# A change to a kernel

A Trainium2 kernel in raw Bass. Each change is traced through the code before it is run; then its result is given, and at the end why.

## The inputs

From the reference program:

~~~python
kernel_name = 'mk_adaln_d1_jaxref_r4_e2a5cf'
~~~

The reference program's inputs, by name, type and shape:

~~~text
L0_attn_hidden_states: float32 [4, 1024, 256]
L0_attn_Wq: float32 [1024, 256]
L0_attn_Wk: float32 [1024, 256]
L0_attn_Wv: float32 [1024, 256]
L0_attn_Wa: float32 [16, 256]
L0_attn_ba: float32 [16]
L0_attn_Wb: float32 [16, 256]
L0_attn_bb: float32 [16]
L0_attn_conv_q_w: float32 [1024, 1, 4]
L0_attn_conv_q_b: float32 [1024]
L0_attn_conv_k_w: float32 [1024, 1, 4]
L0_attn_conv_k_b: float32 [1024]
L0_attn_conv_v_w: float32 [1024, 1, 4]
L0_attn_conv_v_b: float32 [1024]
L0_attn_Wg: float32 [1024, 256]
L0_attn_bg: float32 [1024]
L0_attn_Wo: float32 [256, 1024]
L0_ffn_router_w: float32 [8, 256]
L0_ffn_w1: float32 [8, 512, 256]
L0_ffn_b1: float32 [8, 512]
L0_ffn_w2: float32 [8, 256, 512]
L0_ffn_b2: float32 [8, 256]
L0_c: float32 [4, 256]
L0_wmod: float32 [256, 1536]
~~~

## The kernel

This version passes the check below. Parts that the changes do not touch are left out, as marked.

~~~python
from contextlib import ExitStack
import concourse.bass as bass
from concourse import mybir
ALU = mybir.AluOpType
ACT = mybir.ActivationFunctionType
F32 = mybir.dt.float32
AX_X = mybir.AxisListType.X
P = 128
B, T, D = 4, 1024, 256
H, DH = 16, 64
C = H * DH
E, F = 8, 512
DC = D // P
M = C // P
FC = F // P
NT = T // P
G = 512
GH = T // G
GT = G // P
CLIP = 5.0
LN_EPS = 1e-5
# ... lines 22 to 28 stand in the diff
        def ps_in(stack):
            return lambda name, shape: stack.enter_context(nc.psum_tensor(name, shape, F32))
        def sem(name):
            return top.enter_context(nc.semaphore(name))
        sb = sb_in(top)
# ... lines 34 to 42 stand in the diff
        fmax = sb("fmax", [P, 1])
        flag = top.enter_context(nc.sbuf_tensor("flag", [P, 1], mybir.dt.int32))
        with ExitStack() as st:
            la, bt = sb_in(st)("log_alpha", [P, B * NT, H]), sb_in(st)("beta_tok", [P, B * NT, H])
            gate_logs(nc, sem, wab, bab_row, hT, la, bt)
            delta_fast(nc, sem, ident, wqkv, convp, tri_d, mask_d, hT, la, bt, ab_s, y_s, fmax)
        judge(nc, sem, fmax, flag)
        clipped = nc.values_load(flag[0:1, 0:1], min_val=0, max_val=1)
        with nc.If(clipped > 0):
# ... lines 52 to 68 stand in the diff
        wm = st.enter_context(nc.sbuf_tensor("wmod_sb", [P, DC, 6 * D], F32))
        absg = st.enter_context(nc.sbuf_tensor("gate_size", [P, 2 * B * D], F32))
        sgn = st.enter_context(nc.sbuf_tensor("gate_sign", [P, 2 * B * D], F32))
        raw = st.enter_context(nc.sbuf_tensor("gate_raw", [P, 2 * B * D], F32))
        ones = st.enter_context(nc.sbuf_tensor("ones_row", [P, P], F32))
# ... lines 74 to 77 left out
        def _(sp):
            sp.dma_start(c_sb[:], cT).then_inc(s_load, 16)
            sp.dma_start(wm[:], wmod).then_inc(s_load, 16)
            sp.dma_start(ident[:], ident_d).then_inc(s_load, 16)
# ... lines 82 to 87 stand in the diff
            nc.scalar.activation(sc[:], c_sb[:], ACT.Silu).then_inc(s_silu, 1)
        @block.vector
        def _(dve):
            nc.vector.memset(ones[:], 1.0).then_inc(s_v, 1)
            dve.wait_ge(s_v, 1)
            dve.wait_ge(s_silu, 1)
# ... lines 94 to 97 left out
            dve.wait_ge(s_col, 1)
            nc.vector.tensor_copy(modT[:], pm[:]).then_inc(s_v, 1)
            dve.wait_ge(s_v, 2)
            for part in (CA, CB):
                nc.vector.tensor_scalar(modT[:, 2 * part:2 * part + 2, :], modT[:, 2 * part:2 * part + 2, :], 1.0, None,
                                        ALU.add).then_inc(s_v, 1)
            dve.wait_ge(s_row, 1)
            nc.vector.tensor_copy(raw[:], pg[:].rearrange("p a d -> p (a d)")).then_inc(s_v, 1)
            dve.wait_ge(s_v, 5)
            nc.vector.tensor_scalar(sgn[:], raw[:], 0.0, 2.0, ALU.is_ge, ALU.mult).then_inc(s_v, 1)
            nc.vector.tensor_scalar(absg[:], raw[:], -1.0, None, ALU.mult).then_inc(s_v, 1)
            dve.wait_ge(s_v, 7)
            nc.vector.tensor_tensor(absg[:], absg[:], raw[:], ALU.max).then_inc(s_v, 1)
            nc.vector.tensor_scalar(sgn[:], sgn[:], -1.0, None, ALU.add).then_inc(s_v, 1)
# ... lines 112 to 119 stand in the diff
            pe.wait_ge(s_load, 80)
            pe.wait_ge(s_silu, 1)
            for j in range(12):
# ... lines 123 to 125 left out
            last.then_inc(s_col, 1)
# ... lines 127 to 133 left out
            last.then_inc(s_row, 1)
def norm_first(nc, sem, x, ident, modT, hT):
    s_x, s_st, s_ag, s_sq = sem("x_loaded"), sem("x_stats"), sem("x_moments"), sem("x_root")
    s_rs, s_n, s_t, s_e = sem("x_rstd"), sem("x_normed"), sem("x_turned"), sem("x_kept")
    with ExitStack() as st:
# ... lines 139 to 151 left out
        def _(act):
            act.wait_ge(s_ag, B * NT + 1)
            nc.scalar.activation(sd[:], mv[:, :, 1], ACT.Sqrt, bias=eps[:, 0:1]).then_inc(s_sq, 1)
        @block.vector
        def _(dve):
            nc.vector.memset(eps[:], LN_EPS).then_inc(s_ag, 1)
            dve.wait_ge(s_x, 16 * B)
            with dve.Fori(0, B * NT) as i:
                nc.vector.bn_stats(stats[:, bass.ds(i, 1), :], xs[:, bass.ds(i, 1), :]).then_inc(s_st, 1)
# ... lines 161 to 166 left out
            with dve.Fori(0, B * NT) as i:
                nc.vector.tensor_scalar(xs[:, bass.ds(i, 1), :], xs[:, bass.ds(i, 1), :], mv[:, bass.ds(i, 1), 0],
                                        rstd[:, bass.ds(i, 1)], ALU.subtract, ALU.mult).then_inc(s_n, 1)
# ... lines 170 to 188 left out
def gate_scalars(nc, sem, wab, bab, hT, ab_s):
    s_w, s_p, s_a, s_o = sem("ab_weights"), sem("ab_product"), sem("ab_sigmoid"), sem("ab_stored")
    with ExitStack() as st:
        w = st.enter_context(nc.sbuf_tensor("wab_sb", [P, DC, 2 * H], F32))
        bias = st.enter_context(nc.sbuf_tensor("bab_sb", [2 * H, 1], F32))
# ... lines 194 to 220 left out
def gate_logs(nc, sem, wab, bab_row, hT, la, bt):
    s_w, s_p, s_z, s_a, s_m = (sem("gl_weights"), sem("gl_product"), sem("gl_logits"), sem("gl_act"),
                               sem("gl_mins"))
    N = B * NT
    with ExitStack() as st:
        w = st.enter_context(nc.sbuf_tensor("gl_w", [P, DC, 2 * H], F32))
        bias = st.enter_context(nc.sbuf_tensor("gl_bias", [P, 2 * H], F32))
# ... lines 228 to 244 left out
        def _(dve):
            dve.wait_ge(s_w, 32)
            dve.wait_ge(s_p, 1)
            brow = bias[:].rearrange("p (a h) -> p a h", a=1).broadcast_to([P, N // 2, 2 * H])
            for i in range(2):
                nc.vector.tensor_tensor(z[:, i * N // 2:(i + 1) * N // 2, :], pz[:, i * N // 2:(i + 1) * N // 2, :],
                                        brow, ALU.add).then_inc(s_z, 1)
# ... lines 252 to 258 left out
        def _(act):
            act.wait_ge(s_z, 2)
            nc.scalar.activation(bt[:], z[:, :, H:2 * H], ACT.Sigmoid).then_inc(s_a, 1)
            nc.scalar.activation(az[:], z[:, :, 0:H], ACT.Abs).then_inc(s_a, 1)
            act.wait_ge(s_a, 2)
            nc.scalar.activation(az[:], az[:], ACT.Exp, scale=-1.0).then_inc(s_a, 1)
            act.wait_ge(s_a, 3)
            nc.scalar.activation(az[:], az[:], ACT.Ln, bias=1.0).then_inc(s_a, 1)
TRI64, TRI32, AFTER64, CHUNK0, CHUNK1 = range(5)
CH = 64
HB = 32
NCH = T // CH
NN = 2 * NT * 2
NG_K = 4
LIMIT = 4.99
def delta_fast(nc, sem, ident, wqkv, convp, tri_d, mask_d, hT, la, bt, ab_s, y_s, fmax):
    (s_turn, s_c, s_w, s_ar) = (sem("d_turn"), sem("d_const"), sem("d_weights"), sem("d_alpha_rows"))
    (s_proj, s_raw, s_tap, s_tp, s_silu) = (sem("d_proj"), sem("d_raw"), sem("d_taps"), sem("d_tap_part"),
# ... lines 277 to 283 left out
    (s_kk, s_T, s_kq, s_AT) = (sem("d_kk"), sem("d_T"), sem("d_kq"), sem("d_AT"))
    (s_x0, s_tq, s_sub, s_xt) = (sem("d_x_one"), sem("d_T_turned"), sem("d_subst"), sem("d_X_turned"))
    (s_p1, s_p1e, s_p2, s_p2e) = (sem("d_join1"), sem("d_join1_kept"), sem("d_join2"), sem("d_join2_kept"))
    (s_yk, s_yke, s_g, s_q) = (sem("d_yk"), sem("d_yk_kept"), sem("d_gamma_rows"), sem("d_q_decayed"))
    (s_U, s_Ue, s_S, s_Se, s_y, s_ye) = (sem("d_u"), sem("d_u_kept"), sem("d_s"), sem("d_s_kept"), sem("d_y"),
                                         sem("d_y_kept"))
# ... lines 290 to 296 stand in the diff
            return st.enter_context(nc.sbuf_tensor("d_" + name, [P, *shape], F32))
        tri = sb("tri", 5, P)
        msk = sb("msk", 2 * HB + CH)
# ... lines 300 to 310 stand in the diff
        R = [sb("R0", NN, DH), sb("R1", NN, DH)]
        KG = [sb("KG0", NN, DH), sb("KG1", NN, DH)]
        QA = [sb("QA0", NN, CH), sb("QA1", NN, CH)]
        ksq = KG[0]
        Lm_t = R[0]
# ... lines 316 to 329 stand in the diff
        zero = sb("zero", CH)
        msc = tap
        fm = sb("fm", 8)
        fone = sb("fone", 1)
        ps = st.enter_context(nc.psum_tensor("d_ps", [P, 8, G], F32))
        SA_, SB_, SC_, SD_ = ps[:, 0:2], ps[:, 2:4], ps[:, 4:6], ps[:, 6:8]
        def nview(pair, width):
            return pair.rearrange("p a (n c) -> p (a n) c", c=width)
        half = [slice(0, CH), slice(CH, P)]
# ... lines 339 to 342 left out
        def tile_heads(buf, rows, t8):
            return buf[rows].rearrange("p (b t h) c -> p b t (h c)", b=2, h=2)[:, :, t8, :]
        def wide(ap, n, width):
            return ap.rearrange("p (n a) -> p n a", a=1).broadcast_to([ap.shape[0], n, width])
        def mwide(ap, n):
# ... lines 348 to 365 stand in the diff
                                     ab_s[2 * m + h, 2 * bp + b2:2 * bp + b2 + 1, :].broadcast_to([DH, T])
                                     ).then_inc(s_ar, 16)
                sp.wait_ge(s_ye, 4 * (su + 1))
                for b2 in range(2):
                    sp.dma_start(y_s[2 * bp + b2, m], yT[:, b2, :]).then_inc(s_o, 16)
                sp.wait_ge(s_o, 32 * (su + 1))
                sp.wait_ge(s_end, su + 1)
# ... lines 373 to 396 stand in the diff
                                         ACT.Identity).then_inc(s_ktok, 1)
                act.wait_ge(s_sm, su + 1)
                nc.scalar.activation(ex4[:].rearrange("p a n -> p (a n)"), ps[:, 0, 0:4 * NN],
                                     ACT.Exp).then_inc(s_ex, 1)
                for i, (dst, pair) in enumerate(((Ed, SB_), (Eo, SC_))):
                    act.wait_ge(s_pd, su * 4 + (i + 1))
                    nc.scalar.activation(dst[:], nview(pair, HB), ACT.Exp).then_inc(s_ex, 1)
                for b2, pair in enumerate((SD_, SA_)):
                    act.wait_ge(s_pd, su * 4 + (b2 + 3))
                    for cp in range(2):
                        last = nc.scalar.activation(QA[cp][half[cp], b2 * 16:(b2 + 1) * 16, :],
                                                    nview(pair, CH)[half[cp]], ACT.Exp)
# ... lines 409 to 414 stand in the diff
                        rows = slice(cp * CH, cp * CH + HB)
                        last = nc.scalar.activation(Pp[rows, b2 * 16:(b2 + 1) * 16, :], nview(pair, HB)[rows, 0:16, :],
                                                    ACT.Identity)
                    last.then_inc(s_p1e, 1)
                for b2, pair in enumerate((SD_, SA_)):
                    act.wait_ge(s_p2, su * 2 + (b2 + 1))
                    for cp in range(2):
                        rows = slice(cp * CH, cp * CH + HB)
                        last = nc.scalar.activation(L[cp][rows, b2 * 16:(b2 + 1) * 16, HB:CH],
                                                    nview(pair, HB)[rows, 16:32, :], ACT.Identity, scale=-1.0)
                    last.then_inc(s_p2e, 1)
                for b2, pair in enumerate((SB_, SC_)):
                    act.wait_ge(s_yk, su * 2 + (b2 + 1))
                    for cp in range(2):
# ... lines 429 to 445 stand in the diff
            def body(bp, m, su):
                count = pool.compute_val(su + 1)
                pool.wait_ge(s_c, 32)
                pool.wait_ge(s_turn, count)
                nc.gpsimd.memset(X[:], 0.0).then_inc(s_x0, 1)
                count = pool.compute_val(su * 2 + 1)
                pool.wait_ge(s_c, 32)
                pool.wait_ge(s_x0, count)
                nc.gpsimd.memset(X[:].rearrange("p r c -> p (r c)")[:, 0:HB * HB:HB + 1], 1.0).then_inc(s_x0, 1)
                pool.wait_ge(s_sel, su * 2 + 2)
                nc.gpsimd.tensor_tensor(Lm_d[:], wide(lsu[:], NN, HB), mwide(mask_d32, NN), ALU.mult)
                nc.gpsimd.tensor_tensor(Lm_o[:], wide(lsu[:], NN, HB), mwide(mask_o32, NN), ALU.mult)
                nc.gpsimd.tensor_tensor(Lm_t[:], wide(lsu[:], NN, CH), mwide(mask_t64, NN), ALU.mult).then_inc(s_lm, 1)
                pool.wait_ge(s_ktok, su * 2 + 2)
                nc.gpsimd.tensor_tensor(ksq[:], ktok[:], ktok[:], ALU.mult).then_inc(s_ksq, 1)
                pool.wait_ge(s_ex, su * 5 + 5)
                nc.gpsimd.tensor_tensor(Ed[:], Ed[:], mwide(mask_d32, NN), ALU.mult).then_inc(s_em, 1)
                for cp in range(2):
                    pool.wait_ge(s_em, su * 3 + (cp + 1))
                    nc.gpsimd.tensor_tensor(QA[cp][half[cp]], QA[cp][half[cp]], mwide(mask_t64, NN)[half[cp]],
                                            ALU.mult).then_inc(s_em, 1)
                pool.wait_ge(s_em, su * 3 + 3)
                pool.wait_ge(s_n2, su + 1)
                for cp in range(2):
                    if cp:
                        pool.wait_ge(s_y0, su * 5 + 2)
                    nc.gpsimd.tensor_tensor(KG[cp][half[cp]], ktok[half[cp]], wide(ex4[half[cp], 1, :], NN, DH),
                                            ALU.mult).then_inc(s_y0, 1)
                    pool.wait_ge(s_y0, su * 5 + (2 * cp + 1))
                    rows = half[1 - cp]
                    nc.gpsimd.tensor_tensor(KG[cp][rows], wide(ex4[rows, 2 + cp, :], NN, DH),
                                            mwide(ident[:, rows], NN)[rows], ALU.mult).then_inc(s_y0, 1)
# ... lines 478 to 484 stand in the diff
                        pool.wait_ge(s_zt, su * 2 * NG_K + 2 * (g - 1))
                    nc.gpsimd.tensor_tensor(Z[g % 2][:], Ua[:], wide(kmax[:, :, g], NN, DH), ALU.mult).then_inc(s_z, 1)
            turns(pool, body)
        @block.vector
        def _(dve):
            dve.wait_ge(s_c, 32)
            nc.vector.memset(raw[:, :, 0:4], 0.0).then_inc(s_mx, 1)
            nc.vector.memset(zero[:], 0.0).then_inc(s_mx, 1)
            nc.vector.memset(L[0][HB:CH, :, 0:HB], 0.0).then_inc(s_mx, 1)
# ... lines 494 to 516 stand in the diff
                dve.wait_ge(s_rt, su + 1)
                nc.vector.tensor_scalar(rn[:], rt[:], NORM_EPS, None, ALU.max).then_inc(s_sc, 1)
                dve.wait_ge(s_sc, su * 5 + 1)
                nc.vector.reciprocal(rn[:], rn[:]).then_inc(s_sc, 1)
# ... lines 521 to 529 left out
                nc.vector.tensor_tensor(Ed[:], Ed[:], wide(cc[:], NN, HB), ALU.mult).then_inc(s_ec, 1)
                nc.vector.tensor_tensor(Eo[:], Eo[:], wide(cc[:], NN, HB), ALU.mult).then_inc(s_ec, 1)
                dve.wait_ge(s_ec, su * 2 + 2)
                for b2, pair in enumerate((SD_, SA_)):
                    dve.wait_ge(s_kk, su * 2 + (b2 + 1))
                    ns = slice(b2 * 16, (b2 + 1) * 16)
                    for q4 in range(4):
                        rows = slice(q4 * HB, (q4 + 1) * HB)
                        c0 = (q4 % 2) * HB
                        ins = nc.vector.tensor_tensor(by_head(Td[rows, ns, :]), hview(pair)[rows, :, :, c0:c0 + HB],
                                                      by_head(Ed[rows, ns, :]), ALU.mult)
                        if q4 % 2:
                            ins = nc.vector.tensor_tensor(by_head(To[rows, ns, :]), hview(pair)[rows, :, :, 0:HB],
                                                          by_head(Eo[rows, ns, :]), ALU.mult)
                    ins.then_inc(s_T, 1)
                dve.wait_ge(s_T, su * 2 + 2)
                nc.vector.transpose(Tq[:], Td[:].rearrange("p n s -> p s n")).then_inc(s_tq, 1)
                dve.wait_ge(s_em, su * 3 + 3)
                for b2, pair in enumerate((SD_, SA_)):
                    dve.wait_ge(s_kq, su * 2 + (b2 + 1))
                    ns = slice(b2 * 16, (b2 + 1) * 16)
                    for cp in range(2):
                        a = by_head(QA[cp][half[cp], ns, :])
                        ins = nc.vector.tensor_tensor(a, hview(pair)[half[cp]], a, ALU.mult)
                    ins.then_inc(s_AT, 1)
# ... lines 555 to 573 left out
                nc.vector.transpose(Xn[:].rearrange("p n c -> p c n"),
                                    X[:].rearrange("p r c -> p c r")).then_inc(s_xt, 1)
                for b2, pair in enumerate((SB_, SC_)):
                    dve.wait_ge(s_vt, su * 2 + (b2 + 1))
                    ns = slice(b2 * 16, (b2 + 1) * 16)
                    for cp in range(2):
                        ins = nc.vector.tensor_tensor(R[cp][half[cp], ns, :], nview(pair, DH)[half[cp]],
                                                      wide(brn[half[cp], ns], 16, DH), ALU.mult)
# ... lines 582 to 588 stand in the diff
                                                           arow[:, b2, c * CH:(c + 1) * CH], zero[:], 1.0,
                                                           ALU.mult, ALU.add)
                ins.then_inc(s_g, 1)
                dve.wait_ge(s_g, su + 1)
                for cp in range(2):
                    for h in range(2):
                        for b2 in range(2):
                            ins = nc.vector.tensor_tensor(
                                QA[cp][half[1 - cp], b2 * 16 + h:(b2 + 1) * 16:2, :],
                                qT[half[h], b2, :].rearrange("p (t a c) -> p t a c", a=2, c=CH)[:, :, cp, :],
                                grow[half[h], b2, :].rearrange("p (t a c) -> p t a c", a=2, c=CH)[:, :, cp, :],
                                ALU.mult)
                ins.then_inc(s_q, 1)
                dve.wait_ge(s_ktok, su * 2 + 2)
# ... lines 603 to 608 stand in the diff
                    dve.wait_ge(s_U, su * NCH + (c + 1))
# ... lines 610 to 620 stand in the diff
                    dve.wait_ge(s_zt, su * 2 * NG_K + (i + 1))
                    if i >= 2:
                        dve.wait_ge(s_r, su * 2 * NG_K + (i - 1))
                    for hf in range(2):
                        hs = slice(hf * G, (hf + 1) * G)
                        nc.vector.tensor_tensor_scan(
                            msc[:, i % 2, hs], arow[:, b2, hs], pair[:, hf, :],
                            0.0 if hf == 0 else msc[:, i % 2, G - 1:G], ALU.mult, ALU.add).then_inc(s_m, 1)
                        dve.wait_ge(s_m, su * 4 * NG_K + (2 * i + hf + 1))
# ... lines 630 to 633 left out
                nc.vector.tensor_tensor(fmax[:], fmax[:], fone[:], ALU.max).then_inc(s_end, 1)
            turns(dve, body)
            dve.wait_ge(s_end, TURNS)
# ... lines 637 to 655 stand in the diff
                        last = nc.tensor.transpose(nview(pair, P)[:, t8, :], kT[:, b2, t8 * P:(t8 + 1) * P],
# ... lines 657 to 663 stand in the diff
                last.then_inc(s_sm, 1)
                for a in range(2):
                    last = nc.tensor.matmul(SB_[:, a, :], tri[:, TRI32, :],
                                            Lm_d[:].rearrange("p n c -> p (n c)")[:, a * G:(a + 1) * G],
# ... lines 668 to 683 left out
                for b2, pair in enumerate((SB_, SC_)):
                    pe.wait_ge(s_silu, su * 6 + (5 + b2))
# ... lines 686 to 690 left out
                for other, order, s_done in ((kT, (SD_, SA_), s_kk), (qT, (SD_, SA_), s_kq)):
                    for b2, pair in enumerate(order):
                        freed, kept = (s_ex, su * 5 + (4 + b2)) if other is kT else (s_T, su * 2 + (b2 + 1))
                        count = pe.compute_val(kept)
                        pe.wait_ge(s_c, 32)
                        pe.wait_ge(freed, count)
                        for t8 in range(NT):
                            for h in range(2):
                                for cp in range(2):
                                    c = 2 * t8 + cp
                                    hr, cr = slice(h * DH, (h + 1) * DH), slice(cp * CH, (cp + 1) * CH)
                                    last = nc.tensor.matmul(hview(pair)[cr, t8, h, :],
                                                            kT[hr, b2, c * CH:(c + 1) * CH],
# ... lines 704 to 714 stand in the diff
                            last = nc.tensor.matmul(nview((SD_, SA_)[b2], HB)[lo, n % 16, :], To[hi, n, :],
                                                    L[cp][hi, n, HB:CH], start=True, stop=True)
                    last.then_inc(s_p1, 1)
                for b2 in range(2):
                    count = pe.compute_val(su * 2 + (b2 + 1))
                    pe.wait_ge(s_c, 32)
                    pe.wait_ge(s_p1e, count)
# ... lines 722 to 727 left out
                for b2, pair in enumerate((SB_, SC_)):
                    count, count1, count2 = (pe.compute_val(su * 2 + (b2 + 1)), pe.compute_val(su * 5 + 5),
                                             pe.compute_val(su * 2 + (b2 + 1)))
                    pe.wait_ge(s_c, 32)
                    pe.wait_ge(s_p2e, count)
                    pe.wait_ge(s_y0, count1)
# ... lines 734 to 753 left out
                for c in range(NCH):
                    cp = c % 2
                    if c:
                        pe.wait_ge(s_Se, su * (NCH - 1) + c)
# ... lines 758 to 784 left out
def judge(nc, sem, fmax, flag):
    s_v, s_g = sem("j_vector"), sem("j_all")
# ... lines 787 to 803 left out
def project(nc, sem, wqkv, convp, ones2, hT, qkv_s):
    s_w, s_p, s_raw, s_tap = sem("p_weights"), sem("p_product"), sem("p_raw"), sem("p_taps")
    s_silu, s_sq, s_nn, s_rt = sem("p_silu"), sem("p_square"), sem("p_norm2"), sem("p_norm")
    s_k, s_o, s_z = sem("p_kn"), sem("p_stored"), sem("p_zero")
    s_r, s_tick, s_st = sem("p_recip"), sem("p_tick"), sem("p_unit_stored")
    with ExitStack() as st:
        w = st.enter_context(nc.sbuf_tensor("wqkv_sb", [P, 2, 3, DC, P], F32))
        cw = st.enter_context(nc.sbuf_tensor("convp_sb", [P, 2, 3, 5], F32))
        raw = st.enter_context(nc.sbuf_tensor("raw", [P, 4 + T], F32))
        tap = st.enter_context(nc.sbuf_tensor("tap", [P, T], F32))
        res = st.enter_context(nc.sbuf_tensor("res", [P, 3, T], F32))
# ... lines 815 to 817 left out
        pp = st.enter_context(nc.psum_tensor("pp", [P, 2, T], F32))
# ... lines 819 to 846 left out
        def _(act):
            with act.Fori(0, M) as m:
                act.wait_ge(s_w, m * 32 + 32)
                for b in range(B):
                    for n in range(3):
# ... lines 852 to 859 left out
                        nc.scalar.activation(tap[:], pp[:, u % 2, :], ACT.Identity, bias=cw[:, 0, n, 4:5],
                                             scale=cw[:, 0, n, 3:4]).then_inc(s_raw, 1)
# ... lines 862 to 872 left out
        def _(dve):
            nc.vector.memset(raw[:, 0:4], 0.0).then_inc(s_z, 1)
            with dve.Fori(0, M) as m:
                dve.wait_ge(s_w, m * 32 + 32)
                for b in range(B):
                    for n in range(3):
                        u = 3 * b + n
                        dve.wait_ge(s_raw, 1 + m * (6 * B) + (2 * u + 2))
                        for i, k in enumerate((2, 1, 0)):
                            ins = nc.vector.scalar_tensor_tensor(
# ... lines 883 to 932 left out
def scan(nc, sem, ones2, qkv_s, ab_s, y_s):
# ... lines 934 to 936 left out
    s_ab, s_in, s_d, s_y, s_o = sem("s_ab"), sem("s_in"), sem("s_step"), sem("s_y"), sem("s_out")
    with ExitStack() as st:
        al = st.enter_context(nc.sbuf_tensor("alpha", [P, T], F32))
        be = st.enter_context(nc.sbuf_tensor("beta", [P, T], F32))
        S = st.enter_context(nc.sbuf_tensor("state", [P, HI, DH], F32))
        W = st.enter_context(nc.sbuf_tensor("outer", [P, HI, DH], F32))
        r = st.enter_context(nc.sbuf_tensor("seen", [P, HI], F32))
        u = st.enter_context(nc.sbuf_tensor("update", [P, HI], F32))
# ... lines 945 to 953 left out
        def _(pool):
# ... lines 955 to 960 left out
            with pool.Fori(0, NBK) as n:
# ... lines 962 to 975 left out
                for half in range(2):
                    for b in range(B):
                        pr = slice(half * 64 + b * H, half * 64 + (b + 1) * H)
                        pool.dma_start(y_s[b].rearrange("m (a j) t -> (m a) j t", a=2)
                                     [:, half * HI:(half + 1) * HI, bass.ds(n * TB, TB)], yb[pr]).then_inc(s_o, 16)
                pool.wait_ge(s_o, n * 128 + 128)
                pool.wait_ge(s_tick, 1 + n * 3 + 2)
                nc.gpsimd.tensor_tensor(tick[:], ones2[:, 0:8], ones2[:, 0:8], ALU.add).then_inc(s_tick, 1)
                pool.wait_ge(s_tick, 1 + n * 3 + 3)
                nc.gpsimd.tensor_tensor(tick2[:], ones2[:, 0:8], ones2[:, 0:8], ALU.add).then_inc(s_st, 1)
        @block.vector
        def _(dve):
# ... lines 988 to 992 left out
            with dve.Fori(0, NBK) as n:
# ... lines 994 to 996 left out
                with dve.Fori(0, TB) as t:
# ... lines 998 to 1005 left out
                    nc.vector.tensor_reduce(r[:], W[:], AX_X, ALU.add).then_inc(s_d, 1)
# ... lines 1007 to 1016 left out
                    nc.vector.scalar_tensor_tensor(out=S[:].rearrange("p i j -> p (i j)"),
# ... lines 1018 to 1020 left out
                                                   op1=ALU.add).then_inc(s_d, 1)
                    dve.wait_ge(s_d, base + 6)
                    nc.vector.tensor_scalar(S[:], S[:], CLIP, -CLIP, ALU.min, ALU.max).then_inc(s_d, 1)
                    dve.wait_ge(s_d, base + 7)
                    nc.vector.tensor_tensor(W[:], S[:], q_row, ALU.mult).then_inc(s_d, 1)
                    dve.wait_ge(s_d, base + 8)
                    nc.vector.tensor_reduce(yb[:, :, bass.ds(t, 1)].rearrange("p i a -> p (i a)"), W[:], AX_X,
# ... lines 1028 to 1034 stand in the diff
    with ExitStack() as st:
        wg_sb = st.enter_context(nc.sbuf_tensor("wg_sb", [P, DC, C], F32))
        bg_sb = st.enter_context(nc.sbuf_tensor("bg_sb", [P, M], F32))
        wo_sb = st.enter_context(nc.sbuf_tensor("wo_sb", [P, M, D], F32))
        y = st.enter_context(nc.sbuf_tensor("y", [P, 2, M, G], F32))
# ... lines 1040 to 1044 left out
        NG = B * GH
        @block.sync
        def _(sp):
            sp.dma_start(wg_sb[:], wg).then_inc(s_w, 16)
# ... lines 1049 to 1054 stand in the diff
                sp.dma_start(y[:, g % 2], y_s[g // GH].rearrange("m p t -> p m t")
# ... lines 1056 to 1062 stand in the diff
                    act.wait_ge(s_m, i - 1)
                nc.scalar.activation(g_sb[:, i % 2, :], pg[:, i % 2, :], ACT.Silu,
# ... lines 1065 to 1071 stand in the diff
                    i = g * M + m
                    dve.wait_ge(s_g, i + 1)
                    nc.vector.tensor_tensor(y[:, g % 2, m, :], y[:, g % 2, m, :], g_sb[:, i % 2, :],
                                            ALU.mult).then_inc(s_m, 1)
                for j in range(GT):
# ... lines 1077 to 1080 left out
                    nc.vector.tensor_tensor(tmp[:, i % 2, :], po[:, i % 2, 0:D], gates[:, 0, g // GH, :],
                                            ALU.mult).then_inc(s_t, 1)
                    dve.wait_ge(s_t, i + 1)
                    nc.vector.tensor_tensor(x1[:, i, :], x1[:, i, :], tmp[:, i % 2, :], ALU.add).then_inc(s_x1, 1)
# ... lines 1085 to 1091 stand in the diff
                    if i >= 2:
                        pe.wait_ge(s_g, i - 1)
                    for dc in range(DC):
                        last = nc.tensor.matmul(pg[:, i % 2, :], wg_sb[:, dc, m * P:(m + 1) * P],
                                                hT[:, dc, g * G:(g + 1) * G], start=(dc == 0), stop=(dc == DC - 1))
                    last.then_inc(s_gp, 1)
                pe.wait_ge(s_m, M * (g + 1))
# ... lines 1099 to 1106 left out
def norm_second(nc, sem, ident, modT, rw_sb, b2, x1, h2T, comb, acc):
# ... lines 1108 to 1110 left out
    s_v, s_x, s_c, s_cc = sem("n_vector"), sem("n_exp"), sem("n_comb_turned"), sem("n_comb_kept")
# ... lines 1112 to 1235 left out
def experts(nc, sem, w1, b1, w2, h2T, comb, acc):
    s_w = [sem("e_weights_even"), sem("e_weights_odd")]
    s_h, s_g, s_y, s_a = sem("e_up"), sem("e_gelu"), sem("e_down"), sem("e_acc")
    with ExitStack() as st:
        w1_sb = st.enter_context(nc.sbuf_tensor("w1_sb", [P, 2, DC, F], F32))
        w2_sb = st.enter_context(nc.sbuf_tensor("w2_sb", [P, 2, FC, D], F32))
        b1_sb = st.enter_context(nc.sbuf_tensor("b1_sb", [P, 2, FC], F32))
        hm = st.enter_context(nc.sbuf_tensor("hm", [P, 2, FC, G], F32))
        ph = st.enter_context(nc.psum_tensor("ph", [P, 4, G], F32))
        py = st.enter_context(nc.psum_tensor("py", [P, 4, G], F32))
# ... lines 1246 to 1256 left out
        def _(act):
            with act.Fori(0, E // 2) as e2:
                for p in range(2):
                    act.wait_ge(s_w[p], e2 * 48 + 48)
                    for g in range(NG):
# ... lines 1262 to 1266 left out
                        for f in range(FC):
                            act.wait_ge(s_h, e2 * (2 * NG * FC) + (i * FC + f + 1))
                            nc.scalar.activation(hm[:, i % 2, f, :], ph[:, f % 4, :], ACT.Gelu,
                                                 bias=b1_sb[:, p, f:f + 1]).then_inc(s_g, 1)
# ... lines 1271 to 1313 left out
def finish(nc, sem, gates, x1, acc, out):
    s_m, s_a, s_o = sem("f_scaled"), sem("f_sum"), sem("f_stored")
    with ExitStack() as st:
# ... lines 1317 to 1324 left out
        def _(dve):
            for i in range(B * NT):
                nc.vector.tensor_tensor(acc[:, i, :], acc[:, i, :], gates[:, 1, i // NT, :], ALU.mult).then_inc(s_m, 1)
            for i in range(B * NT):
                dve.wait_ge(s_m, i + 1)
                nc.vector.tensor_tensor(acc[:, i, :], acc[:, i, :], x1[:, i, :], ALU.add).then_inc(s_a, 1)
def kernel(**inputs):
# ... lines 1332 to 1337 left out
    wqkv = np.stack([cols(a["attn_W" + n]).reshape(P, DC, M, P) for n in "qkv"])
    convp = np.stack([np.concatenate([a[f"attn_conv_{n}_w"].reshape(C, 4), a[f"attn_conv_{n}_b"].reshape(C, 1)], 1)
                      .reshape(M, P, 5) for n in "qkv"])
    ident = np.eye(P, dtype=np.float32)
    ones2 = np.kron(np.eye(2, dtype=np.float32), np.ones((DH, DH), np.float32))
# ... lines 1343 to 1372 left out
    feeds, args = {}, []
    for name, v in arrays.items():
        v = np.ascontiguousarray(v)
        feeds[name + "_in"] = v
        args.append(nc.dram_tensor(name + "_in", v.shape, F32, kind="ExternalInput").ap())
    args.append(nc.dram_tensor("out_0", (P, B * NT, D), F32, kind="ExternalOutput").ap())
# ... lines 1379 to 1384 stand in the diff
    return got.transpose(1, 0, 2).reshape(B, T, D)
~~~

## The check

Each version is built for the chip and then run in the instruction-level simulator with its race detector on. The run must end, and the outputs must be finite and agree with the reference within bounds. A version can fail by a data race, a semaphore race, a deadlock, NaN or inf, wrong values, a read of memory that it has not written, or a refusal by the build. The simulator fills memory that was never written with NaN and refuses most reads of bytes that still belong to an earlier tile.

## Change 1, to the kernel above

~~~diff
--- before.py
+++ after.py
@@ -22,7 +22,7 @@
 NORM_EPS = 1e-12
 SA, CA, GA, SB, CB, GB = range(6)
 def adaln_delta_moe(nc, x, cT, wmod, wqkv, convp, wg, bg, wab, bab, wo, rw, w1, b1, w2, b2,
-                    ident_d, ones2_d, tri_d, mask_d, bab_row, out, qkv_s, ab_s, y_s):
+                    ident_d, ones2_d, tri_d, mask_d, bab_row, out, qkv_s, ab_s, y_s, gates_s):
     with ExitStack() as top:
         def sb_in(stack):
             return lambda name, shape: stack.enter_context(nc.sbuf_tensor(name, shape, F32))
@@ -34,9 +34,8 @@
         ident = sb("ident", [P, P])
         ones2 = sb("ones2", [P, P])
         modT = sb("modT", [P, 12, B])
-        gates = sb("gates", [P, 2, B, D])
         rw_sb = sb("rw_sb", [P, DC, E])
-        modulation(nc, top, sem, cT, wmod, rw, ident_d, ones2_d, ident, ones2, modT, gates, rw_sb)
+        modulation(nc, sem, cT, wmod, rw, ident_d, ones2_d, ident, ones2, modT, gates_s, rw_sb)
         hT = sb("hT", [P, DC, B * T])
         norm_first(nc, sem, x, ident, modT, hT)
         gate_scalars(nc, sem, wab, bab, hT, ab_s)
@@ -52,17 +51,19 @@
             project(nc, sem, wqkv, convp, ones2, hT, qkv_s)
             scan(nc, sem, ones2, qkv_s, ab_s, y_s)
         x1 = sb("x1", [P, B * NT, D])
-        attn_out(nc, sem, x, y_s, wg, bg, wo, hT, gates, x1)
+        gates = sb("gates", [P, 2, B, D])
+        attn_out(nc, sem, x, y_s, wg, bg, wo, gates_s, hT, gates, x1)
         h2T = hT
         comb = sb("comb", [P, B * NT, E])
         acc = sb("acc", [P, B * NT, D])
         norm_second(nc, sem, ident, modT, rw_sb, b2, x1, h2T, comb, acc)
         experts(nc, sem, w1, b1, w2, h2T, comb, acc)
         finish(nc, sem, gates, x1, acc, out)
-def modulation(nc, top, sem, cT, wmod, rw, ident_d, ones2_d, ident, ones2, modT, gates, rw_sb):
+def modulation(nc, sem, cT, wmod, rw, ident_d, ones2_d, ident, ones2, modT, gates_s, rw_sb):
     s_load, s_silu, s_bc = sem("mod_loaded"), sem("mod_silu"), sem("mod_spread")
-    s_col, s_row, s_v = sem("mod_columns"), sem("mod_rows"), sem("mod_vector")
+    s_col, s_row, s_v, s_o = sem("mod_columns"), sem("mod_rows"), sem("mod_vector"), sem("mod_stored")
     with ExitStack() as st:
+        gates = st.enter_context(nc.sbuf_tensor("gates_made", [P, 2 * B * D], F32))
         c_sb = st.enter_context(nc.sbuf_tensor("c_sb", [P, DC, B], F32))
         sc = st.enter_context(nc.sbuf_tensor("silu_c", [P, DC, B], F32))
         scb = st.enter_context(nc.sbuf_tensor("silu_c_spread", [P, DC, B, P], F32))
@@ -82,6 +83,9 @@
             sp.dma_start(ones2[:], ones2_d).then_inc(s_load, 16)
             sp.dma_start(rw_sb[:], rw).then_inc(s_load, 16)
             sp.wait_ge(s_load, 80)
+            sp.wait_ge(s_v, 11)
+            sp.dma_start(gates_s, gates[0:1, :]).then_inc(s_o, 16)
+            sp.wait_ge(s_o, 16)
         @block.scalar
         def _(act):
             act.wait_ge(s_load, 80)
@@ -112,8 +116,7 @@
             dve.wait_ge(s_v, 9)
             nc.vector.tensor_scalar(absg[:], absg[:], 0.25, None, ALU.max).then_inc(s_v, 1)
             dve.wait_ge(s_v, 10)
-            nc.vector.tensor_tensor(gates[:].rearrange("p a b d -> p (a b d)"), absg[:], sgn[:],
-                                    ALU.mult).then_inc(s_v, 1)
+            nc.vector.tensor_tensor(gates[:], absg[:], sgn[:], ALU.mult).then_inc(s_v, 1)
             dve.wait_ge(s_v, 11)
         @block.tensor
         def _(pe):
@@ -290,7 +293,8 @@
     (s_ua, s_z, s_zt, s_m, s_r, s_end, s_o) = (sem("d_u_abs"), sem("d_z"), sem("d_z_turned"), sem("d_bound"),
                                                sem("d_bound_max"), sem("d_end"), sem("d_stored"))
     s_mx = sem("d_max")
-    TURNS = (B // 2) * M
+    BP = B // 2
+    TURNS = BP * M
     U6 = [(n, b2) for n in (1, 0, 2) for b2 in range(2)]
     with ExitStack() as st:
         def sb(name, *shape):
@@ -300,11 +304,10 @@
         mask_d32, mask_o32, mask_t64 = msk[:, 0:HB], msk[:, HB:2 * HB], msk[:, 2 * HB:]
         w = sb("w", 3, DC, P)
         cw = sb("cw", 3, 5)
-        raw = sb("raw", 2, 4 + T)
+        raw = sb("raw", 6, 4 + T)
         tap = sb("tap", 2, T)
         qT, kT, vT = sb("qT", 2, T), sb("kT", 2, T), sb("vT", 2, T)
         res = [qT, kT, vT]
-        yT = vT
         lsu, bsu = sb("lsu", NN), sb("bsu", NN)
         ktok = sb("ktok", NN, DH)
         L = [sb("L0", NN, CH), sb("L1", NN, CH)]
@@ -316,14 +319,17 @@
         Pp, Xn = sb("Pp", NN, HB), sb("Xn", NN, HB)
         Lm_d, Lm_o = Pp, Xn
         ex4 = sb("ex4", 4, NN)
-        Ed, Eo = sb("Ed", NN, HB), sb("Eo", NN, HB)
+        EX = sb("EX", 2, HB, HB)
+        Ed, X, Eo = EX[:, 0], EX[:, 1], sb("Eo", NN, HB)
+        Td, To = Ed, Eo
+        Tq = sb("Tq", HB, HB)
+        grow = EX[:].rearrange("p a n c -> p a (n c)")
+        yT = grow
         Y0 = tap[:].rearrange("p a (n c) -> p (a n) c", c=DH)
         Z = KG
         Ua = ktok
-        Td, To, Tq, X = sb("Td", NN, HB), sb("To", NN, HB), sb("Tq", HB, HB), sb("X", HB, HB)
         tmp = Td
         arow = sb("arow", 2, T)
-        grow = raw[:, :, 4:]
         n2, rt, rn, brn, cc, yc = (sb("n2", NN), sb("rt", NN), sb("rn", NN), sb("brn", NN), sb("cc", NN),
                                    sb("yc", NN))
         kmax = sb("kmax", NN, NG_K)
@@ -348,18 +354,21 @@
             return ap.rearrange("p (a c) -> p a c", a=1).broadcast_to([P, n, ap.shape[1]])
         block = st.enter_context(nc.Block())
         def turns(eng, body):
-            with eng.Fori(0, B // 2) as bp:
-                with eng.Fori(0, M) as m:
-                    body(bp, m, bp * M + m)
+            with eng.Fori(0, M) as m:
+                for bp in range(BP):
+                    body(bp, m, m * BP + bp)
         @block.sync
         def _(sp):
             sp.dma_start(tri[:], tri_d).then_inc(s_c, 16)
             sp.dma_start(msk[:], mask_d).then_inc(s_c, 16)
             sp.sem_inc(s_turn, 1)
+            sp.dma_start(w[:], wqkv[0]).then_inc(s_w, 16)
+            sp.dma_start(cw[:], convp[0]).then_inc(s_w, 16)
             for su in range(TURNS):
-                bp, m = su // M, su % M
-                sp.dma_start(w[:], wqkv[m]).then_inc(s_w, 16)
-                sp.dma_start(cw[:], convp[m]).then_inc(s_w, 16)
+                m, bp = su // BP, su % BP
+                if bp == BP - 1:
+                    sp.dma_start(w[:], wqkv[(m + 1) % M]).then_inc(s_w, 16)
+                    sp.dma_start(cw[:], convp[(m + 1) % M]).then_inc(s_w, 16)
                 for b2 in range(2):
                     for h in range(2):
                         sp.dma_start(arow[h * DH:(h + 1) * DH, b2, :],
@@ -373,24 +382,29 @@
                 sp.sem_inc(s_turn, 1)
         @block.scalar
         def _(act):
+            def keep(i, turn, pair):
+                act.wait_ge(s_proj, turn * 6 + (i + 1))
+                nc.scalar.activation(raw[:, i, 4:], pair.rearrange("p a c -> p (a c)"), ACT.Identity).then_inc(s_raw, 1)
+            def tap_first(i, turn):
+                act.wait_ge(s_raw, turn * 6 + (i + 1))
+                if i >= 2:
+                    act.wait_ge(s_silu, turn * 6 + (i - 1))
+                nc.scalar.activation(tap[:, i % 2, :], raw[:, i, 4:], ACT.Identity, bias=cw[:, U6[i][0], 4:5],
+                                     scale=cw[:, U6[i][0], 3:4]).then_inc(s_tap, 1)
+            def silu(i, turn):
+                act.wait_ge(s_tp, turn * 36 + 6 * (i + 1))
+                nc.scalar.activation(res[U6[i][0]][:, U6[i][1], :], tap[:, i % 2, :], ACT.Silu).then_inc(s_silu, 1)
+            act.wait_ge(s_w, 32)
+            for i in range(6):
+                keep(i, 0, (SD_, SA_)[i % 2])
+            for i in range(2):
+                tap_first(i, 0)
+            for i in range(6):
+                silu(i, 0)
+                if i < 4:
+                    tap_first(i + 2, 0)
             def body(bp, m, su):
                 act.wait_ge(s_turn, su + 1)
-                act.wait_ge(s_w, su * 32 + 32)
-                def silu(i):
-                    n, b2 = U6[i]
-                    act.wait_ge(s_tap, su * 6 + (i + 1))
-                    nc.scalar.activation(res[n][:, b2, :], tap[:, i % 2, :], ACT.Silu).then_inc(s_silu, 1)
-                for i, (n, b2) in enumerate(U6):
-                    act.wait_ge(s_proj, su * 6 + (i + 1))
-                    if i >= 2:
-                        act.wait_ge(s_silu, su * 6 + (i - 1))
-                    pp = (SA_, SB_)[i % 2].rearrange("p a c -> p (a c)")
-                    nc.scalar.activation(raw[:, i % 2, 4:], pp, ACT.Identity)
-                    nc.scalar.activation(tap[:, i % 2, :], pp, ACT.Identity, bias=cw[:, n, 4:5],
-                                         scale=cw[:, n, 3:4]).then_inc(s_raw, 1)
-                    if i >= 1:
-                        silu(i - 1)
-                silu(5)
                 for b2, pair in enumerate((SC_, SD_)):
                     act.wait_ge(s_kt, su * 2 + (b2 + 1))
                     nc.scalar.activation(ktok[:, b2 * 16:(b2 + 1) * 16, :], nview(pair, DH),
@@ -409,6 +423,8 @@
                     last.then_inc(s_ex, 1)
                 act.wait_ge(s_n2, su + 1)
                 nc.scalar.activation(rt[:], n2[:], ACT.Sqrt).then_inc(s_rt, 1)
+                for i in range(6):
+                    keep(i, su + 1, (SD_, SA_)[i % 2])
                 for b2, pair in enumerate((SD_, SA_)):
                     act.wait_ge(s_p1, su * 2 + (b2 + 1))
                     for cp in range(2):
@@ -429,17 +445,33 @@
                         last = nc.scalar.activation(L[cp][half[1 - cp], b2 * 16:(b2 + 1) * 16, :],
                                                     nview(pair, CH)[half[1 - cp]], ACT.Identity)
                     last.then_inc(s_yke, 1)
-                for hf in range(2):
+                def keep_y(hf):
                     act.wait_ge(s_y, su * NCH + 8 * (hf + 1))
                     for b2 in range(2):
                         nc.scalar.activation(yT[:, b2, hf * G:(hf + 1) * G], ps[:, 2 * hf + b2, :],
                                              ACT.Identity).then_inc(s_ye, 1)
-                act.wait_ge(s_Ue, su * NCH + NCH)
+                def tiles_of(buf, cp, hf):
+                    return buf[half[cp]].rearrange("p (b t h) c -> p b t (h c)", b=2, h=2)[:, :, 4 * hf:4 * hf + 4, :]
+                def abs_u(hf):
+                    act.wait_ge(s_Ue, su * NCH + 8 * (hf + 1))
+                    for cp in range(2):
+                        last = nc.scalar.activation(tiles_of(Ua, cp, hf), tiles_of(R[cp], cp, hf), ACT.Abs)
+                    last.then_inc(s_ua, 1)
+                if bp == BP - 1:
+                    act.wait_ge(s_w, m * 32 + 64)
+                for i in range(2):
+                    tap_first(i, su + 1)
                 act.wait_ge(s_y0, su * 5 + 5)
                 act.wait_ge(s_km, su + 1)
-                for cp in range(2):
-                    last = nc.scalar.activation(Ua[half[cp]], R[cp][half[cp]], ACT.Abs)
-                last.then_inc(s_ua, 1)
+                for i in range(6):
+                    silu(i, su + 1)
+                    if i < 4:
+                        tap_first(i + 2, su + 1)
+                    if i == 3:
+                        keep_y(0)
+                        abs_u(0)
+                abs_u(1)
+                keep_y(1)
             turns(act, body)
         @block.gpsimd
         def _(pool):
@@ -478,7 +510,7 @@
                 pool.wait_ge(s_y0, su * 5 + 4)
                 pool.wait_ge(s_sc, su * 5 + 5)
                 nc.gpsimd.tensor_tensor(Y0, ktok[:], wide(yc[:], NN, DH), ALU.mult).then_inc(s_y0, 1)
-                pool.wait_ge(s_ua, su + 1)
+                pool.wait_ge(s_ua, su * 2 + 2)
                 pool.wait_ge(s_km, su + 1)
                 for g in range(NG_K):
                     if g >= 2:
@@ -494,23 +526,26 @@
             nc.vector.memset(L[1][CH + HB:P, :, 0:HB], 0.0).then_inc(s_mx, 1)
             nc.vector.memset(fmax[:], 0.0).then_inc(s_mx, 1)
             dve.wait_ge(s_mx, 5)
+            def tap_part(o, turn):
+                i, j, hf = o // 6, o % 6 // 2, o % 2
+                if j == 0:
+                    dve.wait_ge(s_tap, turn * 6 + (i + 1))
+                else:
+                    dve.wait_ge(s_tp, turn * 36 + (o - 1))
+                k, n = 2 - j, U6[i][0]
+                hs = slice(hf * G, (hf + 1) * G)
+                nc.vector.scalar_tensor_tensor(
+                    out=tap[:, i % 2, hs], in0=raw[:, i, 1 + k + hf * G:1 + k + (hf + 1) * G],
+                    scalar=cw[:, n, k:k + 1], in1=tap[:, i % 2, hs], op0=ALU.mult, op1=ALU.add).then_inc(s_tp, 1)
+            dve.wait_ge(s_w, 32)
+            for o in range(36):
+                tap_part(o, 0)
             def body(bp, m, su):
                 dve.wait_ge(s_turn, su + 1)
                 for dst, src in ((lsu, la), (bsu, bt)):
                     nc.vector.tensor_scalar(dst[:].rearrange("p (n h) -> p n h", h=2),
-                                            src[:, bass.ds(bp * 16, 16), bass.ds(m * 2, 2)], 1.0, None,
+                                            src[:, bp * 16:(bp + 1) * 16, bass.ds(m * 2, 2)], 1.0, None,
                                             ALU.mult).then_inc(s_sel, 1)
-                dve.wait_ge(s_w, su * 32 + 32)
-                for i, (n, b2) in enumerate(U6):
-                    dve.wait_ge(s_raw, su * 6 + (i + 1))
-                    for j, k in enumerate((2, 1, 0)):
-                        ins = nc.vector.scalar_tensor_tensor(
-                            out=tap[:, i % 2, :], in0=raw[:, i % 2, 1 + k:1 + k + T], scalar=cw[:, n, k:k + 1],
-                            in1=tap[:, i % 2, :], op0=ALU.mult, op1=ALU.add)
-                        if j < 2:
-                            ins.then_inc(s_tp, 1)
-                            dve.wait_ge(s_tp, su * 12 + (2 * i + j + 1))
-                    ins.then_inc(s_tap, 1)
                 dve.wait_ge(s_ksq, su + 1)
                 nc.vector.tensor_reduce(n2[:], ksq[:], AX_X,
                                         ALU.add).then_inc(s_n2, 1)
@@ -582,7 +617,7 @@
                     ins = nc.vector.memset(R[0][half[1], b2 * 16:b2 * 16 + 2, :], 0.0)
                     ins.then_inc(s_v0, 1)
                 dve.wait_ge(s_ar, su * 64 + 64)
-                dve.wait_ge(s_tap, su * 6 + 6)
+                dve.wait_ge(s_xt, su + 1)
                 for b2 in range(2):
                     for c in range(NCH):
                         ins = nc.vector.tensor_tensor_scan(grow[:, b2, c * CH:(c + 1) * CH],
@@ -603,6 +638,8 @@
                 nc.vector.tensor_reduce(kmax[:].rearrange("p n g -> p (n g)"),
                                         ktok[:].rearrange("p n (g c) -> p (n g) c", g=NG_K), AX_X, ALU.max,
                                         apply_absolute_value=True).then_inc(s_km, 1)
+                if bp == BP - 1:
+                    dve.wait_ge(s_w, m * 32 + 64)
                 for c in range(NCH):
                     t8, cp = c // 2, c % 2
                     rows = half[cp]
@@ -610,11 +647,16 @@
                     nc.vector.tensor_copy(tile_heads(R[cp], rows, t8),
                                           ps[rows, 6, 0:4 * DH].rearrange("p (b c) -> p b c", b=2)
                                           ).then_inc(s_Ue, 1)
+                    tap_part(2 * c, su + 1)
                     if c < NCH - 1:
                         dve.wait_ge(s_S, su * (NCH - 1) + (c + 1))
                         nc.vector.tensor_copy(tile_heads(R[1 - cp], rows, (c + 1) // 2),
                                               ps[rows, 7, 0:4 * DH].rearrange("p (b c) -> p b c", b=2)
                                               ).then_inc(s_Se, 1)
+                    tap_part(2 * c + 1, su + 1)
+                for o in range(2 * NCH - 1, 36):
+                    tap_part(o, su + 1)
+                dve.wait_ge(s_silu, su * 6 + 12)
                 for i in range(2 * NG_K):
                     g, b2 = i // 2, i % 2
                     pair = (SC_, SD_)[i % 2]
@@ -637,19 +679,21 @@
         @block.tensor
         def _(pe):
             pe.wait_ge(s_c, 32)
+            def proj(i, turn, bp):
+                n, b2 = U6[i]
+                if i >= 2:
+                    pe.wait_ge(s_raw, turn * 6 + (i - 1))
+                for g in range(GH):
+                    for dc in range(DC):
+                        last = nc.tensor.matmul((SD_, SA_)[i % 2][:, g, :], w[:, n, dc, :],
+                                                hT[:, dc, (2 * bp + b2) * T + g * G:(2 * bp + b2) * T + (g + 1) * G],
+                                                start=(dc == 0), stop=(dc == DC - 1))
+                last.then_inc(s_proj, 1)
+            pe.wait_ge(s_w, 32)
+            for i in range(6):
+                proj(i, 0, 0)
             def body(bp, m, su):
                 pe.wait_ge(s_turn, su + 1)
-                pe.wait_ge(s_w, su * 32 + 32)
-                for i, (n, b2) in enumerate(U6):
-                    if i >= 2:
-                        pe.wait_ge(s_raw, su * 6 + (i - 1))
-                    pair = (SA_, SB_)[i % 2]
-                    for g in range(GH):
-                        for dc in range(DC):
-                            last = nc.tensor.matmul(pair[:, g, :], w[:, n, dc, :],
-                                                    hT[:, dc, bass.ds(bp * (2 * T) + (b2 * T + g * G), G)],
-                                                    start=(dc == 0), stop=(dc == DC - 1))
-                    last.then_inc(s_proj, 1)
                 for b2, pair in enumerate((SC_, SD_)):
                     pe.wait_ge(s_silu, su * 6 + (b2 + 1))
                     for t8 in range(NT):
@@ -657,7 +701,6 @@
                                                    ident[:])
                     last.then_inc(s_kt, 1)
                 pe.wait_ge(s_lm, su + 1)
-                pe.wait_ge(s_raw, su * 6 + 6)
                 for i, c in enumerate((TRI64, AFTER64, CHUNK0, CHUNK1)):
                     last = nc.tensor.matmul(ps[:, 0, i * NN:(i + 1) * NN], tri[:, c, :], lsu[:], start=True,
                                             stop=True)
@@ -704,11 +747,17 @@
                                                             other[hr, b2, c * CH:(c + 1) * CH],
                                                             start=True, stop=True)
                         last.then_inc(s_done, 1)
+                if bp == BP - 1:
+                    pe.wait_ge(s_w, m * 32 + 64)
+                for i in range(6):
+                    if i < 2:
+                        pe.wait_ge(s_AT, su * 2 + (i + 1))
+                    proj(i, su + 1, (bp + 1) % BP)
                 for b2 in range(2):
-                    count, count1 = pe.compute_val(su + 1), pe.compute_val(su * 2 + (b2 + 1))
+                    count, count1 = pe.compute_val(su + 1), pe.compute_val(su * 6 + (11 + b2))
                     pe.wait_ge(s_c, 32)
                     pe.wait_ge(s_xt, count)
-                    pe.wait_ge(s_AT, count1)
+                    pe.wait_ge(s_raw, count1)
                     for n in range(b2 * 16, (b2 + 1) * 16):
                         for cp in range(2):
                             lo, hi = slice(cp * CH, cp * CH + HB), slice(cp * CH + HB, (cp + 1) * CH)
@@ -1028,7 +1077,7 @@
                                             ALU.add).then_inc(s_d, 1)
                 dve.wait_ge(s_d, n * (TB * NS) + (TB * NS + 1))
                 nc.vector.tensor_copy(r[:], u[:]).then_inc(s_y, 1)
-def attn_out(nc, sem, x, y_s, wg, bg, wo, hT, gates, x1):
+def attn_out(nc, sem, x, y_s, wg, bg, wo, gates_s, hT, gates, x1):
     s_y = [sem("o_y_even"), sem("o_y_odd")]
     s_w, s_gp, s_g = sem("o_weights"), sem("o_gate_product"), sem("o_gate")
     s_m, s_op, s_t, s_x1 = sem("o_gated"), sem("o_product"), sem("o_scaled"), sem("o_x1")
@@ -1049,6 +1098,8 @@
             sp.dma_start(bg_sb[:], bg).then_inc(s_w, 16)
             sp.dma_start(wo_sb[:], wo).then_inc(s_w, 16)
             sp.dma_start(x1[:], x).then_inc(s_w, 16)
+            sp.dma_start(gates[:].rearrange("p a b d -> p (a b d)"),
+                         gates_s.broadcast_to([P, 2 * B * D])).then_inc(s_w, 16)
             for g in range(NG):
                 if g >= 2:
                     sp.wait_ge(s_op, GT * (g - 1))
@@ -1056,7 +1107,7 @@
                              [:, :, (g % GH) * G:(g % GH + 1) * G]).then_inc(s_y[g % 2], 16)
         @block.scalar
         def _(act):
-            act.wait_ge(s_w, 64)
+            act.wait_ge(s_w, 80)
             for i in range(NG * M):
                 act.wait_ge(s_gp, i + 1)
                 if i >= 2:
@@ -1065,7 +1116,7 @@
                                      bias=bg_sb[:, i % M:i % M + 1]).then_inc(s_g, 1)
         @block.vector
         def _(dve):
-            dve.wait_ge(s_w, 64)
+            dve.wait_ge(s_w, 80)
             for g in range(NG):
                 dve.wait_ge(s_y[g % 2], 16 * (g // 2 + 1))
                 for m in range(M):
@@ -1085,7 +1136,7 @@
             dve.wait_ge(s_x1, NG * GT)
         @block.tensor
         def _(pe):
-            pe.wait_ge(s_w, 64)
+            pe.wait_ge(s_w, 80)
             for g in range(NG):
                 for m in range(M):
                     i = g * M + m
@@ -1379,6 +1430,7 @@
     args.append(nc.dram_tensor("qkv_scratch", (3, B, M, P, T), F32, kind="Internal").ap())
     args.append(nc.dram_tensor("ab_scratch", (2 * H, B, T), F32, kind="Internal").ap())
     args.append(nc.dram_tensor("y_scratch", (B, M, P, T), F32, kind="Internal").ap())
+    args.append(nc.dram_tensor("gates_scratch", (1, 2 * B * D), F32, kind="Internal").ap())
     adaln_delta_moe(nc, *args)
     r = run_bass_kernel_spmd(nc, [feeds], core_ids=[0])
     got = np.asarray(r.results[0]["out_0"]).reshape(P, B * NT, D)
~~~

### Trace

1. The hunks in order.
- `gates` leaves the early allocation; `modulation` builds `gates_made`, stores row 0 to `gates_s` after `s_v` 11; `attn_out` reloads it by broadcast, `s_w` waits 64 to 80.
- `raw` grows to 6 slots; `EX` holds `Ed` and `X`; `Td = Ed`, `To = Eo`; `grow` and `yT` alias `EX`.
- `turns`: m outer, bp unrolled, su = 2m + bp.
- Sync: `w`, `cw` loaded once, then reloaded for m+1 at the top of each turn with bp = 1.
- Scalar: `keep`, `tap_first`, `silu` run for turn su+1 inside turn su; prologue for turn 0; `s_ua` twice a turn.
- GpSimd: `s_ua` wait su*2+2.
- Vector: `tap_part`, 36 counts of `s_tp` per turn, spread through the chunk loop; tail loop `range(2 * NCH - 1, 36)`; `s_xt` wait before the scan; `s_silu` wait su*6+12.
- Tensor: `proj` into `SD_`/`SA_`; `s_raw` wait su*6+11+b2 replaces `s_AT`.
- DRAM tensor `gates_scratch`.

2. Gates. `s_v` increments: memset 1, copy 2, two adds 4, raw 5, two ops 7, two ops 9, max 10, product 11. The store waits for 11, then `s_o` 16 closes it. In `attn_out` five DMAs give 80, and all three engines wait for 80. The rows come from a product with `scb`, the spread of silu(c); its lines are left out, so equality of all partitions is not printed.

3. Weights. Is `w`/`cw` overwritten while read? At su = 1 the sync queue issues the reload after `s_end` 1. The readers of the m = 0 weights are the turn 0 prologue and the turn 1 work done during su = 0. Vector's `tap_part` ops precede its `s_end` increment; `dve.wait_ge(s_silu, su * 6 + 12)` = 12 covers scalar's `tap_first` and, through `s_raw` and `s_proj`, the matmuls. Readers at su = 1 wait for `s_w` m*32+64 = 64: 32 first plus 32. At su = 15, m = 7: 288 = 32 + 8*32. The counts agree.

4. Prologue. Scalar does six `keep`, `s_raw` 1..6; `proj` i waits `s_raw` i-1 for the bank pair used at i-2. `tap_first(0)`, `tap_first(1)` give `s_tap` 2. Vector o = 0..5 needs `s_tap` 1; `silu(0)` waits `s_tp` 6; `tap_first(2)` waits `s_silu` 1. Vector runs 36 parts: `s_tp` = 36 = turn 1 base. `raw[:, :, 0:4]` is zeroed for all six slots before `s_mx` 5. No cycle here.

5. The chunk loop, su = 0, turn 1. NCH = 1024/64 = 16. Each c calls `tap_part(2 * c)` and `tap_part(2 * c + 1)`, the second outside the `if c < NCH - 1`. For c = 0: o = 0, 1. For c = 7: o = 14, 15. For c = 15: o = 30, 31. So o = 0..31 are issued, `s_tp` reaches 36 + 32 = 68. The tail starts at 2*16 - 1 = 31: o = 31, 32, 33, 34, 35. The part o = 31 is issued twice, and the turn increments `s_tp` 37 times against the 36 that every wait assumes.

6. What o = 31 is: i = 5, j = 0, hf = 1, k = 2, n = U6[5][0] = 2, b2 = 1. It adds `cw[:, 2, 2]` times shifted `raw` into `tap[:, 1, 512:1024]`, in place. Done twice, the tap-2 term of v for the second batch, tokens 512..1023, is doubled: the values are wrong on every turn from 1 on.

7. Is the second o = 31 ordered after the first? With j = 0 its only wait is `dve.wait_ge(s_tap, turn * 6 + (i + 1))` = 12, already met. At c = 15 the first o = 31 is the instruction just before it; the `s_Se` copy is skipped. It reads `in1=tap[:, 1, hs]` and writes the same bytes that its predecessor is writing, and nothing waits for `s_tp` 68 between them. The Trainium skill, "VectorE: DVE Perf Modes", states that the pipeline drain does not make a read-after-write on the same engine safe and that a semaphore between the two does. This is an unordered pair on SBUF, on every schedule.

8. Later effects of the extra count. Increments: o30 → 67, o31 → 68, repeat → 69, o32 → 70, o33 → 71, o34 → 72, o35 → 73. o33 (hf = 1) waits 36 + 32 = 68, met by the first o31, not by the repeat that wrote its input. `silu(5, 1)` waits 36 + 36 = 72, met by o34, while o35 still writes `tap[:, 1, 512:]`: a second, cross-engine race. At the start of turn 2 the `s_tp` waits are short by one, at the start of turn 3 by two. All increments come from one engine, so a value maps to one increment; these are data races, not ambiguous waits.

9. Is a hang met before c = 15 of su = 0? Tensor: `proj(0, 1)` waits `s_AT` 1, `proj(1, 1)` waits `s_AT` 2; vector gives these after `s_rt`, which scalar increments before its `keep` calls. `keep(i, 1)` waits `s_proj` 7+i. Vector o = 0 needs `s_tap` 7, given after `s_yke`; o = 12 (c = 6) needs `s_tap` 9, after `silu(0)` at `s_tp` 42, reached at c = 2. `keep_y(0)` and `abs_u(0)` wait for 8 chunks, placed after `silu(3)` (`s_tp` 60, c = 11) and `tap_first(5)`. o = 30 needs `s_tap` 12, issued before those waits. The chain runs through, as far as printed.

10. Earlier races from the aliases. `memset(X)` waits `s_turn`, which follows the `yT` stores (`s_o`). The scan into `grow` waits `s_xt`, after the last read of `X`; `tmp = Td` is read only in the left-out substitution before that. `keep_y` overwrites `grow` after `s_y`; the `s_q` wait on tensor is in left-out lines. `silu(i, su+1)` overwrites `kT`, `qT`, `vT` after `s_km` (vector, after `s_q`) and `s_tp`; `tap_first` overwrites `Y0` after the `s_yk` waits, behind matmuls that wait `s_y0`. In-place `Td = Ed` is elementwise with equal patterns. `p1` matmuls into `SD_`/`SA_` wait `s_raw` 11 and 12, the last keeps of those pairs. No printed line shows an earlier fault.

11. Space. `raw` +4*4112 = 16448 bytes; freed: `gates` 8192, `Td` 4096, `To` 4096, so about +64 bytes net; the full total is not formed here. `gates_made` adds 8192 in a phase where the top-level `gates` is gone.

12. Weighing. The repeated `tap_part(31)` is certain on every schedule, at the end of turn su = 0. It first shows as two back-to-back in-place vector writes to `tap[:, 1, 512:1024]` with no wait, followed by `silu(5)` reading before o35 ends. Wrong values would only be seen at the end of the run. The forecast is a data race.

Verdict before the run: it fails with a data race (chance of passing: 3 in 100).

### Result

The version failed with a data race.

~~~text
RaceCondition: Single-core race (core 0)
READ(d_tap) without proper synchronization with prior op WRITE(d_tap) which is DVE instruction #382, but this READ is only synchronized with DVE instructions through #378.
Prior Instruction I-1958 : DVE TensorScalarPtr wait:S[d_taps]>=R[DVE_tmp_1953] out=[dt.float32@d_tap_set+1536:[[2048, 128], [1, 512]]] in=[dt.float32@d_raw_set+5655:[[6168, 128], [1, 512]], dt.float32@d_cw_set+12:[[15, 128], [1, 1]], dt.float32@d_tap_set+1536:[[2048, 128], [1, 512]]] op0=AluOpType.mult reverse0=False op1=AluOpType.add reverse1=False apply_transpose=False is_tensor_scalar_addr=False is_scalar_tensor_tensor=True is_tensor_tensor_scan=False negate_second_output=False  update:S[d_tap_part]++1
Current Instruction I-1960 : DVE TensorScalarPtr wait:S[d_taps]>=R[DVE_tmp_1953] out=[dt.float32@d_tap_set+1536:[[2048, 128], [1, 512]]] in=[dt.float32@d_raw_set+5655:[[6168, 128], [1, 512]], dt.float32@d_cw_set+12:[[15, 128], [1, 1]], dt.float32@d_tap_set+1536:[[2048, 128], [1, 512]]] op0=AluOpType.mult reverse0=False op1=AluOpType.add reverse1=False apply_transpose=False is_tensor_scalar_addr=False is_scalar_tensor_tensor=True is_tensor_tensor_scan=False negate_second_output=False  update:S[d_tap_part]++1
~~~

## Trying a fix

Steps 5 to 7 found this. I-1958 and I-1960 both write `d_tap_set+1536`, slot 1 from column 512, from `d_raw_set+5655` = 5*1028 + 515 and `d_cw_set+12` = 2*5 + 2: o = 31 twice. The tail has to start at 32, since the loop already issues 31.

~~~diff
--- before.py
+++ after.py
@@ -655,5 +655,5 @@
                                               ).then_inc(s_Se, 1)
                     tap_part(2 * c + 1, su + 1)
-                for o in range(2 * NCH - 1, 36):
+                for o in range(2 * NCH, 36):
                     tap_part(o, su + 1)
                 dve.wait_ge(s_silu, su * 6 + 12)
~~~

The loop issues o = 0 to 31 and the tail 32 to 35, so each turn gives `s_tp` exactly 36 counts. Part 33 then waits for the only part 31, and `silu(5)` for part 35. No space or wait is added. The remaining risk is a fault hidden by the early stop: an alias of `EX` or `tap`, a bank pair, or a wait in left-out lines. The printed orders hold, so passing is likely. Chance of passing: 91 in 100.

The patched version passed the check.

The run confirms that the one-line patch clears the check; the patched version was not run on a chip. It cures the fault: each part is issued once, no order is added, and nothing of the change is given up. Moving `tap_part(2 * c + 1, su + 1)` inside `if c < NCH - 1` and keeping the tail at 31 would also do. The alias, bank and wait hunks passed only together, so none is proven alone.

## Why change 1 failed

The rule comes from the Trainium skill, "VectorE: DVE Perf Modes": the pipeline drain does not make a read-after-write on the same engine safe, and a semaphore wait between the two does. Before the change each later tap of a tile was held by `dve.wait_ge(s_tp, su * 12 + (2 * i + j + 1))`, and one loop issued every tap once.

A chip would be harmed too (not run): the code adds the tap term twice, and later `s_tp` waits pass early.

The trace in hindsight. Steps 5 and 7 decided it, and both hold: the index count on the last trip, and the wait that cannot order the repeat. The second fault, in step 8 (`silu(5)` released at 72 while o = 35 still writes), was not reported and is absent from the patched version, since the same line restores 36 counts a turn. Steps 2 and 10 rested on left-out lines: equal gate rows, the readers of `tmp`, the tensor wait on `s_q`. Step 11 left the space total open. The patched version settles these for the build and the simulator only.

To carry over. When numbered parts of an in-place accumulation are split between a loop and a tail loop, list the indices issued on the last trip against the tail's start, and compare the total increments with the per-turn constant in the semaphore waits.
